# A change to a kernel

A Trainium2 kernel in Tile. Each change is traced through the code before it is run; then its result is given, and at the end why.

## The kernel

This version passes the check below. Parts that the changes do not touch are left out, as marked.

~~~python
from contextlib import ExitStack
import concourse.bass as bass
import concourse.tile as tile
from concourse import mybir
from concourse.masks import make_identity
from concourse._compat import with_exitstack
F32 = mybir.dt.float32
F16 = mybir.dt.float16
BF16 = mybir.dt.bfloat16
FP8 = mybir.dt.float8e4
I32 = mybir.dt.int32
I8 = mybir.dt.int8
# ... lines 13 to 18 left out
P = 128
N = 4096
F = 256
NT = N // P
KT = F // P
BT = 4
W = BT * P
NB = NT // BT
JG = 8
NEG_SLOPE = 0.2
SLOPE = 1.0 - NEG_SLOPE
EPS = 1e-5
BANK = 512
SHIFT = 40.0
ONE = 56.0
H4, D4 = 4, 64
C4 = D4 + 1
VW = 2 * C4 * 3
# ... lines 37 to 40 left out
LEAD = 6
MIX = 17
# ... lines 43 to 46 left out
HEADS = (4, 4, 2, 2)
WIDTH = (65, 65, 129, 257)
VALS = tuple(h * w for h, w in zip(HEADS, WIDTH))
LOGS = (3, 3, 2, 1)
EXPS = (1, 1, 0, 0)
TERMS = tuple(a + b for a, b in zip(LOGS, EXPS))
ROW = tuple(v + 2 * t for v, t in zip(VALS, TERMS))
KEXP = 10.0
WHOLE = (0, 0, 3, 1)
# ... lines 56 to 83 left out
def kernel_body(ctx: ExitStack, tc: tile.TileContext, ins: dict, out: bass.AP):
    nc = tc.nc
    const = ctx.enter_context(tc.tile_pool(name="const", bufs=1))
    dram = ctx.enter_context(tc.tile_pool(name="xs", bufs=1, space=DRAM))
    ident = const.tile([P, P], F32, name="ident")
    make_identity(nc, ident)
    shared = {
# ... lines 91 to 93 left out
        "shift1": const.tile([P, 1], F32, name="shift1"),
        "shift2": const.tile([P, 1], F32, name="shift2"),
        "shift3": const.tile([4, 4], F32, name="shift3"),
        "zero": const.tile([4, 4], F32, name="zero"),
# ... lines 98 to 119 left out
class Program:
    def __init__(self, tc, ctx, ins, out, shared):
        self.tc, self.nc, self.ins, self.out, self.shared = tc, tc.nc, ins, out, shared
        self.ctx = ctx
        self.wpool = self.pool("w", 2)
        self.small = self.pool("small", 1)
        self.io = self.pool("pio", 2)
        self.g0 = self.pool("g0", 16)
        self.wp = self.pool("wp", 10)
        self.ld = self.pool("ld", 4)
        self.ep = self.pool("ep", 2)
        self.ptwo = [self.pool(f"ptwo{k}", 2, space=PSUM) for k in range(2)]
        self.pfour = self.pool("pfour", 4, space=PSUM)
        self.banks = self.pfour
    def pool(self, name, bufs, **kw):
        return self.ctx.enter_context(self.tc.tile_pool(name=name, bufs=bufs, **kw))
    @staticmethod
    def bank(pool):
        return pool.tile([P, BANK], F32, name="bank")
    def weights(self, n):
        nc, ins, H = self.nc, self.ins, HEADS[n]
        V = F if n < 3 else 2 * F
        wext = self.wpool.tile([P, KT, 2 * F + 4 * H4], F32, name="wext")
        ablks, nats, brow = [], [], None
        if n < 2:
            nc.sync.dma_start(out=wext[:, :, :F], in_=to_tiles(ins[f"W{n}T"]))
            for k, a in enumerate(("src", "dst")):
                ablk = self.small.tile([P, KT, H4], F32, name=f"ablk{k}")
                nc.vector.memset(ablk, 0.0)
                for h in range(H4):
                    r = slice((h % 2) * D4, (h % 2) * D4 + D4)
                    vec = ins["a0s" if k == 0 else "a0d"][h] if n == 0 else ins["a1"][h, k * D4:(k + 1) * D4]
                    load_vec(nc, ablk[r, h // 2, h:h + 1], vec)
                ablks.append(ablk)
                nats.append(ins[f"W{n}"])
        elif n == 2:
            nc.sync.dma_start(out=wext[:, :, :F], in_=to_tiles(ins["W23T"]))
            for k in range(2):
                ablk = self.small.tile([P, KT, 2], F32, name=f"ablk{k}")
                nc.vector.memset(ablk, 0.0)
                for h in range(2):
                    load_vec(nc, ablk[:, h, h:h + 1], ins["a2"][h, k * P:(k + 1) * P])
                ablks.append(ablk)
                nats.append(ins["W21" if k == 0 else "W22"])
            brow = self.small.tile([1, F + 3 * H], F32, name="brow")
            nc.sync.dma_start(out=brow[:, :F], in_=ins["b23"].rearrange("(o f) -> o f", o=1))
            ones = self.small.tile([1, P], F32, name="ones")
            nc.vector.memset(ones, 1.0)
            self.ones = ones
        else:
            fc = to_tiles(ins["fc3"])
            for k in range(2):
                nc.sync.dma_start(out=wext[:, :, k * F:(k + 1) * F], in_=fc[:, k * KT:(k + 1) * KT, :])
                ablk = self.small.tile([P, KT, 1], F32, name=f"ablk{k}")
                for q in range(KT):
                    load_vec(nc, ablk[:, q, 0:1], ins["a3"][(k * KT + q) * P:(k * KT + q + 1) * P])
                ablks.append(ablk)
                nats.append(ins["W3T"])
        T = TERMS[n]
        def scaled(dst, src, k):
            nc.vector.tensor_scalar(dst[:, k * T:(k + 1) * T], src, SLOPE, None, op0=ALU.mult)
            if k == 1:
                nc.vector.tensor_scalar(dst[:, 2 * T:3 * T], src, NEG_SLOPE, None, op0=ALU.mult)
                if n == 3:
                    nc.vector.tensor_scalar(dst[:, 3 * T:4 * T], src, -NEG_SLOPE, None, op0=ALU.mult)
        for k in range(2):
            nat = self.io.tile([P, KT, F], F32, name="nat")
            nc.sync.dma_start(out=nat, in_=to_tiles(nats[k]))
            for m in range(KT):
                pw = self.bank(self.banks)
                for q in range(KT):
                    nc.tensor.matmul(pw[:, :T], nat[:, q, m * P:(m + 1) * P], ablks[k][:, q, :],
                                     start=(q == 0), stop=(q == KT - 1))
                scaled(wext[:, m, V:], pw[:, :T], k)
            if n == 2:
                bcol = self.small.tile([P, KT], F32, name=f"bcol{k}")
                for q in range(KT):
                    load_vec(nc, bcol[:, q:q + 1], ins["b21" if k == 0 else "b22"][q * P:(q + 1) * P])
                pb = self.bank(self.banks)
                for q in range(KT):
                    nc.tensor.matmul(pb[:1, :T], bcol[:, q:q + 1], ablks[k][:, q, :],
# ... lines 201 to 249 stand in the diff
            return ctx.enter_context(tc.tile_pool(name=name, bufs=bufs))
        cst, rawp, mkp, ohp = pool("icst", 1), pool("raw", 4), pool("imk", 2), pool("oh", 8)
        wk, cmp_ = pool("iwk", 2), pool("cm", 3)
        iotaI = wk.tile([P, WMAX], I32, name="iotaI", bufs=1)
        nc.gpsimd.iota(iotaI, pattern=[[1, WMAX]], base=1, channel_multiplier=0)
        iota = cst.tile([P, WMAX], F16, name="iota")
        nc.vector.tensor_copy(iota, iotaI)
        node = cst.tile([P, NT], I32, name="node")
        nc.gpsimd.iota(node, pattern=[[P, NT]], base=0, channel_multiplier=1)
        dig = cst.tile([P, NT, 4], FP8, name="dig")
        nc.vector.memset(dig, 0.0)
        for k, sh in enumerate((8, 4, 0)):
            d = cst.tile([P, NT], I32, name=f"d{k}")
            nc.vector.tensor_scalar(d, node, sh, 15, op0=ALU.logical_shift_right, op1=ALU.bitwise_and)
            nc.vector.tensor_copy(dig[:, :, k], d, saturate=False)
        digw = dig.rearrange("p j c -> p (j c)").bitcast(I32)
        ones = cst.tile([P, P], BF16, name="ones")
        nc.vector.memset(ones, 1.0)
        tri = cst.tile([P, P], BF16, name="tri")
        nc.gpsimd.affine_select(out=tri, in_=ones, pattern=[[1, P]], compare_op=ALU.is_gt, fill=0.0,
                                base=0, channel_multiplier=-1)
        bt = cst.tile([P, BT, NT], BF16, name="bt")
        tot = cst.tile([P, BT], BF16, name="tot")
        nc.gpsimd.affine_select(out=tot, in_=ones[:, :BT], pattern=[[-NT, BT]], compare_op=ALU.is_ge, fill=0.0,
                                base=0, channel_multiplier=1)
# ... lines 275 to 277 left out
        nc.vector.tensor_copy(bt, full.to_broadcast([P, BT, NT]))
        nc.gpsimd.affine_select(out=bt[:, :, :MIX], in_=bt[:, :, :MIX], pattern=[[NT, BT], [1, MIX]],
                                compare_op=ALU.is_gt, fill=0.0, base=0, channel_multiplier=-1)
        nc.vector.tensor_scalar(bt[:, :, MIX:], bt[:, :, MIX:], -1.0, None, op0=ALU.mult)
        nc.gpsimd.affine_select(out=bt[:, :, MIX:], in_=bt[:, :, MIX:], pattern=[[-NT, BT], [-1, NT - MIX]],
                                compare_op=ALU.is_ge, fill=0.0, base=-MIX, channel_multiplier=1)
# ... lines 284 to 287 left out
        for j in range(NT):
            m = 0
            while m < NT:
# ... lines 291 to 294 left out
                while e < NT and e != j and WINDOW[e, j] == WINDOW[m, j]:
                    e += 1
                a, n = WINDOW[m, j]
                nc.gpsimd.memset(lo[:, m:e, j], a * P - 1.0 - (CAP if j >= MIX else 0))
                nc.gpsimd.memset(wid[:, m:e, j], float(n * P))
                m = e
        total = cst.tile([P, NT], F32, name="total")
        bad = cst.tile([P, BT, NT], F32, name="bad")
        nc.vector.memset(bad, 0.0)
        class Block:
            def __init__(self, blk):
                self.blk = blk
                self.mk = mkp.tile([P, NT, BT, MC], U8, name="mk")
                self.red = wk.tile([P, BT, NT], F32, name="red")
            def prepare(self, part):
# ... lines 310 to 312 left out
                q0, q1 = part * JG, (part + 1) * JG
                for q in range(q0, q1, 2):
                    raw = rawp.tile([P, 2, W], I32, name="raw")
                    nc.sync.dma_start(out=raw, in_=ins["adjB"][blk, :, q:q + 2, :])
                    src = raw.rearrange("p j (t i) -> p j t i", t=BT)
                    nc.scalar.activation(mk[:, q:q + 2, :, :P], src, AF.Copy, scale=EDGE)
                nc.vector.tensor_copy(mkw[:, q0:q1, :, P // 4:],
                                      digw[:, q0:q1].rearrange("p (j t o) -> p j t o", t=1, o=1)
                                      .to_broadcast([P, JG, BT, 1]))
                nc.vector.tensor_reduce(self.red[:, :, q0:q1].rearrange("p t j -> p j t"),
                                        mkw[:, q0:q1, :, :P // 4], AX.X, ALU.max)
                if part == BT - 1:
                    self.places()
            def places(self):
                blk = self.blk
                if blk >= NB - max(WHOLE):
                    nc.sync.dma_start(out=shared["maskW"][blk], in_=self.mk)
# ... lines 330 to 333 left out
                pt = prog.bank(prog.pfour)
# ... lines 335 to 347 left out
                nc.vector.tensor_tensor(here, here, hit, op=ALU.mult)
                nc.vector.tensor_copy(total[:, ms], pq[:, P:P + BT])
                for col in (wid[:, ms, :], None):
                    off = wk.tile([P, BT, NT], F32, name="off")
                    if col is None:
# ... lines 353 to 357 left out
            def pack(self, it):
                m, mk = self.blk * BT + it, self.mk
                cm = cmp_.tile([P, NP, P], U8, name="cm")
                nc.scalar.copy(cm[:, FRONT, :], mk[:, m, it, :P])
                order = [j for j in range(NT) if j != m]
                touches = {}
                for j in order:
                    a, n = WINDOW[m, j]
                    for k in range(a, a + n):
                        touches.setdefault(k // 3, []).append((j, k))
                accs = {}
                for j in order:
# ... lines 370 to 373 left out
                    for k in range(a, a + n):
                        b, s = divmod(k, 3)
                        if b not in accs:
                            accs[b] = prog.bank(prog.pfour)
                        nc.tensor.matmul(accs[b][:, s * MC:(s + 1) * MC], oh[:, (k - a) * P:(k - a + 1) * P],
                                         mk[:, j, it, :].bitcast(FP8), start=touches[b][0] == (j, k),
                                         stop=touches[b][-1] == (j, k), skip_group_check=True)
                        if touches[b][-1] == (j, k):
                            e = min(3, NG - 3 * b)
                            got = accs[b][:, :e * MC].rearrange("p (s c) -> p s c", c=MC)
                            o = 3 * b + (3 * b >= FRONT)
                            nc.scalar.activation(cm[:, o:o + e, :], got[:, :, :P], AF.Copy, scale=EDGE / 2.0)
                            nc.scalar.copy(self.num[:, it, 3 * b:3 * b + e, :], got[:, :, P:])
                nc.sync.dma_start(out=shared["maskC"][m], in_=cm)
                num = self.num[:, it]
                t = wk.tile([P, NG], F32, name="t")
                nc.vector.scalar_tensor_tensor(t, num[:, :, 0], 16.0, num[:, :, 1], op0=ALU.mult, op1=ALU.add)
                nc.vector.scalar_tensor_tensor(t, t, 16.0, num[:, :, 2], op0=ALU.mult, op1=ALU.add)
                nc.vector.tensor_scalar(shared["idx"][:, m, :FRONT], t[:, :FRONT], float(MIX * P - 1), None, op0=ALU.min)
                nc.vector.tensor_scalar(shared["idx"][:, m, FRONT:], t[:, FRONT:], float(N - 1), None, op0=ALU.min)
        prog = self
        block = Block(0)
        for part in range(BT):
            block.prepare(part)
            yield
        for blk in range(NB):
            following = Block(blk + 1) if blk + 1 < NB else None
            for it in range(BT):
                block.pack(it)
                if following is not None:
                    following.prepare(it)
                yield
            block = following
        col = wk.tile([P, 2], F32, name="col", bufs=1)
        nc.vector.tensor_reduce(col[:, 0:1], bad.rearrange("p m j -> p (m j)"), AX.X, ALU.max)
        nc.vector.tensor_scalar(total, total, float(CAP), None, op0=ALU.is_gt)
        nc.vector.tensor_reduce(col[:, 1:2], total, AX.X, ALU.max)
        nc.vector.tensor_tensor(col[:, 0:1], col[:, 0:1], col[:, 1:2], op=ALU.max)
        pf = self.bank(self.pfour)
        nc.tensor.transpose(pf[:1, :P], col[:, 0:1], shared["ident"])
        worst = wk.tile([1, 1], F32, name="worst", bufs=1)
        nc.vector.tensor_reduce(worst, pf[:1, :P], AX.X, ALU.max)
        nc.vector.tensor_copy(shared["flag"], worst)
    def run(self):
        ins, nc = self.ins, self.nc
        w0 = self.weights(0)
# ... lines 420 to 434 stand in the diff
                    next(lists)
                layer.part(m, 1)
            for _ in lists:
                pass
        self.g1 = self.pool("g1", 14)
        self.bk, self.vp, self.dp = self.pool("bk", 1), self.pool("vp", 6), self.pool("dp", 6)
        self.mwp = self.pool("mwp", 2)
        for n in (1, 2, 3):
            following = Layer(self, n)
            layer.close(following)
# ... lines 445 to 450 stand in the diff
        self.slots = {}
        self.accs = None
    def place(self, pos):
        L, n = self.layer, self.layer.n
        per = 1 if n == 3 else 2
        s = pos // per
        if s not in self.slots:
            pool = L.prog.g1 if n == 3 and pos >= HALF else L.prog.g0
            self.slots[s] = pool.tile([P, 2 * ROW[0]], F32, name="G")
        c = (pos % per) * ROW[n]
        return self.slots[s][:, c:c + ROW[n]]
    def load(self, half):
        L, m, n = self.layer, self.m, self.layer.n
        prog, nc, sh = L.prog, L.nc, L.shared
        if half == 0:
            self.S = prog.ld.tile([P, H4, P], F32, name="S")
            nc.sync.dma_start(out=self.S[:, :TERMS[n]], in_=sh["e"][n][m].partition_broadcast(P))
            self.mk = prog.ld.tile([P, NP, P], U8, name="mk")
            nc.sync.dma_start(out=self.mk, in_=sh["maskC"][m])
        else:
            self.y = L.load_x(m)
        for pos in range(HALF * half, HALF * (half + 1)):
            if pos == FRONT:
                nc.sync.dma_start(out=self.place(pos), in_=sh["v"][n][m * P:(m + 1) * P, :])
                continue
            t = pos - (pos > FRONT)
            nc.gpsimd.indirect_dma_start(
                out=self.place(pos), out_offset=None, in_=sh["v"][n][:NODES[t], :],
                in_offset=bass.IndirectOffsetOnAxis(ap=sh["idx"][:, m, t:t + 1], axis=0))
    def half(self, half):
        L, n, nc = self.layer, self.layer.n, self.layer.nc
        prog, sh, S = L.prog, L.shared, self.S
        H, Wd, V, T, A = HEADS[n], WIDTH[n], VALS[n], TERMS[n], LOGS[n]
        if self.accs is None:
            pool = prog.ptwo[1 if n == 3 and self.m % 2 else 0]
            self.accs = [prog.bank(pool) for _ in range(2 if n == 3 else 1)]
        accs = self.accs
        G = [self.place(half * HALF + k) for k in range(HALF)]
        mh = self.mk[:, half * HALF:(half + 1) * HALF, :]
        w = [prog.wp.tile([P, HALF, P], F32, name="w") for _ in range(H)]
        def d(k, h):
            return G[k][:, V + T + h:V + T + h + 1]
        if n == 3:
            for k in range(HALF):
                nc.scalar.activation(w[0][:, k, :], S[:, 0, :], AF.Relu, bias=d(k, 0))
            nc.scalar.activation(w[1], w[0], AF.Exp, scale=-1.0)
            nc.vector.tensor_tensor(w[1], w[1], mh, op=ALU.mult)
            nc.scalar.activation(w[0], w[0], AF.Exp, bias=sh["shift2"])
            nc.vector.tensor_tensor(w[0], w[0], mh, op=ALU.mult)
            heads = (1, 0)
        else:
            for h in range(A, T):
                for k in range(HALF):
                    nc.vector.tensor_scalar(w[h][:, k, :], S[:, h, :], d(k, h), LEAST, op0=ALU.mult, op1=ALU.max)
                nc.vector.tensor_tensor(w[h], w[h], mh, op=ALU.mult)
            for h in range(A):
                for k in range(HALF):
                    nc.scalar.activation(w[h][:, k, :], S[:, h, :], AF.Exp, bias=d(k, h))
                nc.vector.scalar_tensor_tensor(w[h], w[h], LEAST, mh, op0=ALU.max, op1=ALU.mult)
            heads = list(range(A, H)) + list(range(A))
        for h in heads:
            for k in range(HALF):
                pos = half * HALF + k
                how = dict(start=pos == 0 and (n == 3 or h == heads[0]), stop=pos == NP - 1, skip_group_check=True)
                v = G[k][:, h * Wd:(h + 1) * Wd]
                if n < 2:
                    nc.tensor.matmul(accs[0][:Wd, h * P:(h + 1) * P], v, w[h][:, k, :], **how)
# ... lines 518 to 532 stand in the diff
        self.layer.finish(self.m, self.accs[-1], self.y, z)
class Layer:
    def __init__(self, prog, n):
        self.prog, self.n, self.nc, self.shared = prog, n, prog.nc, prog.shared
        self.count = NT - WHOLE[n] * BT
        self.tiles = {}
        self.loaded = set()
# ... lines 540 to 546 stand in the diff
        return self.tiles[m]
    def load(self, m, half):
# ... lines 549 to 559 stand in the diff
            self.used += 1
        if self.used == self.total:
            next(self.units, None)
# ... lines 563 to 602 stand in the diff
            following.load(3, 0)
    def whole_rows(self):
        n, nc, prog, sh = self.n, self.nc, self.prog, self.shared
        H, Wd, T = HEADS[n], WIDTH[n], TERMS[n]
        groups = [range(H)] if n < 3 else [(0,), (1,)]
        for blk in range(NB - WHOLE[n], NB):
            tiles = range(blk * BT, (blk + 1) * BT)
            S = prog.bk.tile([P, T, BT, P], F32, name="Sw")
            for it, m in enumerate(tiles):
                nc.sync.dma_start(out=S[:, :, it, :], in_=sh["e"][n][m].partition_broadcast(P))
            zs = [None] * BT
            for heads in groups:
                accs = [prog.bank(prog.pfour) for _ in range(BT)]
                c0, c1 = heads[0] * Wd, (heads[-1] + 1) * Wd
                vs, mws = {}, {}
                def fetch(j):
                    if j >= NT:
                        return
                    if j % JG == 0:
                        mws[j] = prog.mwp.tile([P, JG, BT, MC], U8, name="mw")
                        nc.sync.dma_start(out=mws[j], in_=sh["maskW"][blk, :, j:j + JG])
                    vs[j] = prog.vp.tile([P, c1 - c0], F32, name="vw")
                    nc.sync.dma_start(out=vs[j], in_=sh["v"][n][j * P:(j + 1) * P, c0:c1])
                for j in range(4):
                    fetch(j)
                for j in range(NT):
                    fetch(j + 4)
                    mj = mws[j - j % JG][:, j % JG, :, :P]
                    v = vs.pop(j)
                    for h in heads:
                        p = prog.dp.tile([P, BT, P], F32, name="pw")
                        d = sh["d"][n][:, j, h if n < 3 else 0:h + 1 if n < 3 else 1]
                        if n < 3:
                            nc.scalar.activation(p, S[:, h], AF.Exp, bias=d)
                            nc.vector.scalar_tensor_tensor(p, p, LEAST, mj, op0=ALU.max, op1=ALU.mult)
                        else:
                            nc.scalar.activation(p, S[:, 0], AF.Relu, bias=d)
                            if h == 0:
                                nc.scalar.activation(p, p, AF.Exp, bias=sh["shift2"])
                            else:
                                nc.scalar.activation(p, p, AF.Exp, scale=-1.0)
                            nc.vector.tensor_tensor(p, p, mj, op=ALU.mult)
                        c = h * Wd - c0
                        for it in range(BT):
                            nc.tensor.matmul(accs[it][:, c:c + Wd], p[:, it, :], v[:, c:c + Wd],
                                             start=(j == 0 and h == heads[0]), stop=(j == NT - 1),
                                             skip_group_check=True)
                    yield
                if n == 3 and heads[0] == 0:
                    for it in range(BT):
                        zs[it] = self.positive(accs[it], whole=True)
            for it, m in enumerate(tiles):
                y = self.load_x(m)
# ... lines 656 to 662 stand in the diff
        self.nc.sync.dma_start(out=y, in_=src[m * P:(m + 1) * P, :])
        return y
    def norm(self, y):
        nc, ep = self.nc, self.prog.ep
        st = ep.tile([P, 6], F32, name="st")
        nc.vector.bn_stats(st, y)
        mv = ep.tile([P, 2], F32, name="mv")
        nc.vector.bn_aggr(mv, st)
        v = ep.tile([P, 1], F32, name="v")
        nc.vector.tensor_scalar(v, mv[:, 1:2], EPS, None, op0=ALU.add)
        b = ep.tile([P, 1], I32, name="b")
        nc.vector.tensor_scalar(b, v.bitcast(I32), 1, None, op0=ALU.logical_shift_right)
        nc.vector.tensor_scalar(b, b, -1.0, float(0x5F3759DF), op0=ALU.mult, op1=ALU.add)
        r = b.bitcast(F32)
        u = ep.tile([P, 1], F32, name="u")
        for _ in range(3):
            nc.vector.scalar_tensor_tensor(u, r, v, r, op0=ALU.mult, op1=ALU.mult)
            nc.vector.tensor_scalar(u, u, -0.5, 1.5, op0=ALU.mult, op1=ALU.add)
            nc.vector.tensor_tensor(r, r, u, op=ALU.mult)
        nc.vector.tensor_scalar(y, y, mv[:, 0:1], r, op0=ALU.subtract, op1=ALU.mult)
    def positive(self, acc, whole=False):
        nc, D, Wd = self.nc, WIDTH[3] - 1, WIDTH[3]
        rec = self.prog.ep.tile([P, 1], F32, name="recp")
        nc.vector.reciprocal(rec, acc[:, D:Wd])
        pool = self.prog.bk if whole else self.prog.ep
        z = pool.tile([P, F], F32, name="zw", bufs=BT) if whole else pool.tile([P, F], F32, name="z")
        nc.scalar.activation(z, acc[:, :D], AF.Copy, scale=rec)
        return z
    def finish(self, m, acc, y, z):
        n, nc, ep = self.n, self.nc, self.prog.ep
        H, Wd, V = HEADS[n], WIDTH[n], VALS[n]
        D = Wd - 1
        rec = ep.tile([P, H4], F32, name="rec")
        if n < 3:
            z = ep.tile([P, F], F32, name="z")
            a = acc[:, :V].rearrange("p (h c) -> p h c", h=H)
            r = rec[:, :H].rearrange("p (h o) -> p h o", o=1)
            nc.vector.reciprocal(r, a[:, :, D:])
            nc.vector.tensor_tensor(z.rearrange("p (h c) -> p h c", h=H), a[:, :, :D],
                                    r.to_broadcast([P, H, D]), op=ALU.mult)
            nc.vector.tensor_tensor(y, y, z, op=ALU.add)
        else:
            nc.vector.reciprocal(rec[:, 0:1], acc[:, D:Wd])
            nc.vector.tensor_scalar(rec[:, 0:1], rec[:, 0:1], -1.0, None, op0=ALU.mult)
            nc.vector.scalar_tensor_tensor(z, acc[:, :D], rec[:, 0:1], z, op0=ALU.mult, op1=ALU.add)
            e = ep.tile([P, F], F32, name="e")
            nc.vector.tensor_scalar(e, z, 0.0, None, op0=ALU.min)
            nc.scalar.activation(e, e, AF.Exp)
            nc.vector.scalar_tensor_tensor(y, z, 0.0, y, op0=ALU.max, op1=ALU.add)
            nc.vector.scalar_tensor_tensor(y, e, -1.0, y, op0=ALU.add, op1=ALU.add)
        self.norm(y)
        dst = self.prog.out if n == 3 else self.shared["x"][n + 1]
        nc.sync.dma_start(out=dst[m * P:(m + 1) * P, :], in_=y)
@with_exitstack
def dense_layers(ctx: ExitStack, tc: tile.TileContext, ins: dict, out: bass.AP, ident):
    nc = tc.nc
    const = ctx.enter_context(tc.tile_pool(name="dconst", bufs=1))
    wpool = ctx.enter_context(tc.tile_pool(name="w", bufs=2))
    once = ctx.enter_context(tc.tile_pool(name="once", bufs=1))
    srows = ctx.enter_context(tc.tile_pool(name="srows", bufs=5))
    small = ctx.enter_context(tc.tile_pool(name="small", bufs=1))
    node = ctx.enter_context(tc.tile_pool(name="node", bufs=2))
    vpool = ctx.enter_context(tc.tile_pool(name="v", bufs=1))
    mkpool = ctx.enter_context(tc.tile_pool(name="mk", bufs=6))
    work = ctx.enter_context(tc.tile_pool(name="work", bufs=3))
    mpool = ctx.enter_context(tc.tile_pool(name="m", bufs=3))
    xio = ctx.enter_context(tc.tile_pool(name="xio", bufs=2))
    dram = ctx.enter_context(tc.tile_pool(name="dxs", bufs=1, space=DRAM))
    pacc = ctx.enter_context(tc.tile_pool(name="pacc", bufs=6, space=PSUM))
    pmisc = ctx.enter_context(tc.tile_pool(name="pmisc", bufs=2, space=PSUM))
    ones = const.tile([1, P], F32, name="ones")
    nc.vector.memset(ones, 1.0)
# ... lines 735 to 739 left out
    vD = [None, dram.tile([H4, P, NT, VW], BF16, name="v1"),
# ... lines 741 to 755 left out
    def weights_heads4(wT, nat, src, dst):
        wext = wpool.tile([P, KT, F + 8], F32, name="wext")
# ... lines 758 to 771 left out
    def weights2():
        H = 2
        wext = wpool.tile([P, KT, F + 8], F32, name="wext")
        nc.sync.dma_start(out=wext[:, :, :F], in_=to_tiles(ins["W23T"]))
        brow = small.tile([1, F + 2 * H], F32, name="brow")
# ... lines 777 to 792 left out
    def weights3():
        wext = once.tile([P, KT, 2 * F + 2], F32, name="wext3")
# ... lines 795 to 803 left out
    class Nodes:
        def __init__(self, n, weights):
            self.n = n
            self.H = (4, 4, 2, 1)[n]
            self.wext, self.brow = weights
            H = self.H
            self.d = node.tile([P, NT, 4], F32, name="d")
            self.e = node.tile([P, NT, 4], F32, name="e")
            self.g = node.tile([P, NT, 4], F32, name="g")
            if n == 0:
                self.home()
        def home(self):
# ... lines 816 to 824 left out
            last = NT - BT
# ... lines 826 to 831 left out
        def project(self, x, blk):
            n, H = self.n, self.H
            stay = n == 0 or blk == NB - 1
            sblk = xio.tile([P, 4, BT], F32, name="sblk")
            for it in range(BT):
                j = blk * BT + it
                pt = psum_misc()
                for k in range(KT):
                    nc.tensor.transpose(pt[:, k * P:(k + 1) * P], x[:, it, k * P:(k + 1) * P], ident)
                xT = xio.tile([P, KT, P], F32, name="xT")
                nc.scalar.copy(xT, pt[:, :F].rearrange("p (k i) -> p k i", k=KT))
                def product(c0, c1):
                    pp = psum_misc()
                    for k in range(KT):
                        nc.tensor.matmul(pp[:, :c1 - c0], xT[:, k, :], self.wext[:, k, c0:c1],
                                         start=(k == 0), stop=(k == KT - 1 and self.brow is None))
                    if self.brow is not None:
                        nc.tensor.matmul(pp[:, :c1 - c0], ones, self.brow, start=False, stop=True)
                    return pp
                if n < 2:
                    pp = product(0, F + 2 * H)
                    self.terms(pp[:, F:F + H], pp[:, F + H:F + 2 * H], sblk, j, it)
                    self.split(pp, j, stay)
                elif n == 2:
                    pp = product(0, F + 2 * H)
                    self.terms(pp[:, F:F + H], pp[:, F + H:F + 2 * H], sblk, j, it)
                    t, jt = divmod(j, 16)
                    dst = self.v[t][:, jt, :] if stay else xio.tile([P, 258], F32, name="st")
# ... lines 860 to 864 left out
                else:
                    t, jt = divmod(j, 16)
                    for sign in range(2):
                        pp = product(0 if sign == 0 else 2 + F, 2 + F if sign == 0 else 2 + 2 * F)
                        c0 = 2 if sign == 0 else 0
# ... lines 870 to 872 left out
                        dst = self.v[tt][:, jt, :] if stay else xio.tile([P, F + 1], F32, name="st")
# ... lines 874 to 877 left out
            tiles = slice(blk * BT, (blk + 1) * BT)
            if n < 2:
                nc.scalar.activation(self.g[:, tiles, :], sblk.rearrange("p h t -> p t h"), AF.Exp, scale=-SLOPE)
            elif n == 2:
                nc.scalar.activation(self.e[:, tiles, :H], self.d[:, tiles, :H], AF.Exp, scale=NEG_SLOPE,
                                     bias=self.cshift(NEG_SLOPE))
            else:
                nc.scalar.activation(self.e[:, tiles, 0], self.d[:, tiles, 0], AF.Exp, scale=NEG_SLOPE,
                                     bias=self.cshift(NEG_SLOPE))
                nc.scalar.activation(self.e[:, tiles, 1], self.d[:, tiles, 1], AF.Exp, scale=NEG_SLOPE,
                                     bias=self.cshift(-NEG_SLOPE))
# ... lines 889 to 901 left out
        def terms(self, s, d, sblk, j, it):
            n, H = self.n, self.H
# ... lines 904 to 912 left out
        def split(self, pp, j, stay):
            V = xio.tile([P, H4, 2, C4], F32, name="V")
# ... lines 915 to 928 left out
            else:
                st = xio.tile([P, H4, VW], BF16, name="st")
                nc.scalar.copy(st.rearrange("p h (c a) -> p h a c", a=3), parts)
                nc.sync.dma_start(out=vD[self.n][:, :, j, :].rearrange("h p c -> p h c"), in_=st)
    def masks(n, blk):
        tiles = []
# ... lines 935 to 962 left out
    def norm(y):
        mv = xio.tile([P, BT, 2], F32, name="mv")
        for it in range(BT):
            st = xio.tile([P, 6], F32, name="bst")
# ... lines 967 to 974 left out
    def attend_bits(nodes, blk, h, mk, sb, y):
        accs = [pacc.tile([P, BANK], F32, name="acc") for _ in range(BT)]
# ... lines 977 to 1007 left out
        rec = xio.tile([P, BT], F32, name="rec")
# ... lines 1009 to 1012 left out
    def attend_weights(nodes, blk, v, mk, sb):
# ... lines 1014 to 1016 left out
        accs = [pacc.tile([P, BANK], F32, name="acc") for _ in range(-(-BT // per))]
# ... lines 1018 to 1031 left out
        slots = [accs[it // per][:, (it % per) * w:(it % per + 1) * w] for it in range(BT)]
        rec = xio.tile([P, BT], F32, name="rec")
        for b, acc in enumerate(accs):
# ... lines 1035 to 1038 left out
    def layer(nodes, following):
        n = nodes.n
        nxt = following() if following is not None else None
# ... lines 1042 to 1087 left out
def kernel(**inputs):
# ... lines 1089 to 1116 left out
    arrays, ins = {}, {}
    for name, v in laid.items():
        v = _np.ascontiguousarray(v)
        arrays[f"in_{name}_dram"] = v
        ins[name] = nc.dram_tensor(f"in_{name}_dram", v.shape, _mybir.dt.from_np(v.dtype),
# ... lines 1122 to 1127 left out
~~~

## The check

Each version is built for the chip and then run in the instruction-level simulator with its race detector on. The run must end, and the outputs must be finite and agree with the reference within bounds. A version can fail by a data race, a semaphore race, a deadlock, NaN or inf, wrong values, a read of memory that it has not written, or a refusal by the build. The simulator fills memory that was never written with NaN and refuses most reads of bytes that still belong to an earlier tile. Tile gives a tile its slot at its first write; tiles of one tag take their slots in the order in which the code first writes them, while other ready work may be reordered; a deadlock over slots is found when the kernel is built. The race detector takes semaphore waits and drains, with what follows from them, as order. Queue order serves between TensorE's matmuls and transposes, except in the row-tile case below; on another engine it does not order a compute instruction's write after an earlier compute instruction's read, whatever the distance. It also counts as data races, when nothing orders them, two engines on one PSUM bank and 32-partition quadrant, reads included; two matmuls from different row tiles of one tiling mode into one bank and quadrant; and two Pool instructions in which different Q7 cores both read or both write the same 16 partitions, the cores being counted from each operand's start partition. A wait on an engine's compute instruction covers its earlier compute instructions. Most reads of SBUF or PSUM bytes last written under another tensor's name are refused, padding included.

## Change 1, to the kernel above

~~~diff
--- before.py
+++ after.py
@@ -201,49 +201,6 @@
                                      start=(q == 0), stop=(q == KT - 1))
                 scaled(brow[:, V:], pb[:1, :T], k)
         return wext, brow
-    def project(self, n, weights, x, m):
-        nc, H, D = self.nc, HEADS[n], WIDTH[n] - 1
-        wext, brow = weights
-        V = F if n < 3 else 2 * F
-        pt = self.bank(self.banks)
-        for k in range(KT):
-            nc.tensor.transpose(pt[:, k * P:(k + 1) * P], x[:, k * P:(k + 1) * P], self.shared["ident"])
-        xT = self.io.tile([P, KT, P], F32, name="xT")
-        nc.scalar.copy(xT, pt[:, :F].rearrange("p (k i) -> p k i", k=KT))
-        def product(c0, c1):
-            pp = self.bank(self.banks)
-            for k in range(KT):
-                nc.tensor.matmul(pp[:, :c1 - c0], xT[:, k, :], wext[:, k, c0:c1],
-                                 start=(k == 0), stop=(k == KT - 1 and brow is None))
-            if brow is not None:
-                nc.tensor.matmul(pp[:, :c1 - c0], self.ones, brow, start=False, stop=True)
-            return pp
-        T, A = TERMS[n], LOGS[n]
-        row = self.io.tile([P, ROW[n]], F32, name="row")
-        vals = row[:, :VALS[n]].rearrange("p (h c) -> p h c", h=H)
-        terms = row[:, VALS[n]:].rearrange("p (k t) -> p k t", k=2)
-        if n < 3:
-            prods = [(product(0, V + 2 * T + H), 0, H)]
-        else:
-            prods = [(product(0, F), 0, 1), (product(F, 2 * F + 2 * T + H), 1, 2)]
-        sc = prods[-1][0][:, F:]
-        nc.scalar.activation(vals[:, :, D:], sc[:, 2 * T:2 * T + H].rearrange("p (h o) -> p h o", o=1), AF.Exp)
-        st = sc[:, :2 * T].rearrange("p (k t) -> p k t", k=2)
-        nc.vector.tensor_copy(terms[:, :, :A], st[:, :, :A])
-        if WHOLE[n]:
-            nc.vector.tensor_copy(self.shared["d"][n][:, m, :], st[:, 1, :])
-        if EXPS[n]:
-            nc.scalar.activation(terms[:, :, A:], st[:, :, A:], AF.Exp, bias=self.shared["shift1"])
-        for pp, h0, h1 in prods:
-            nc.vector.tensor_tensor(vals[:, h0:h1, :D], pp[:, :F].rearrange("p (h c) -> p h c", h=h1 - h0),
-                                    vals[:, h0:h1, D:].to_broadcast([P, h1 - h0, D]), op=ALU.mult)
-        nc.sync.dma_start(out=self.shared["v"][n][m * P:(m + 1) * P, :], in_=row)
-        pe = self.bank(self.banks)
-        nc.tensor.transpose(pe[:T, :P], terms[:, 0, :], self.shared["ident"])
-        erow = self.io.tile([4, P], F32, name="erow")
-        shift = self.shared["shift3"] if n < 3 else self.shared["zero"]
-        nc.scalar.activation(erow[:T, :], pe[:T, :P], AF.Identity, bias=shift[:T, A:A + 1])
-        nc.sync.dma_start(out=self.shared["e"][n][m], in_=erow[:T, :])
     def lists(self, ctx):
         tc, nc, ins, shared = self.tc, self.nc, self.ins, self.shared
         def pool(name, bufs):
@@ -420,15 +377,18 @@
         layer = Layer(self, 0)
         with ExitStack() as ctx:
             lists = self.lists(ctx)
-            xin = ctx.enter_context(self.tc.tile_pool(name="xin", bufs=3))
-            for m in range(NT):
-                if m < BT:
+            xin = ctx.enter_context(self.tc.tile_pool(name="xin", bufs=4))
+            line = []
+            for m in range(NT + 5):
+                if m < BT or (m % BT == 0 and m < (LEAD + 1) * BT):
                     next(lists)
-                elif m % BT == 0 and m < (LEAD + 1) * BT:
-                    next(lists)
-                x = xin.tile([P, F], F32, name="x")
-                nc.sync.dma_start(out=x, in_=ins["x"][m * P:(m + 1) * P, :])
-                self.project(0, w0, x, m)
+                if m < NT:
+                    x = xin.tile([P, F], F32, name="x")
+                    nc.sync.dma_start(out=x, in_=ins["x"][m * P:(m + 1) * P, :])
+                    line.append(Projection(self, 0, w0, x, m, (self.ptwo[0], self.ptwo[1], self.pfour)))
+                for k, step in enumerate(Projection.STEPS):
+                    if 0 <= m - k < NT:
+                        step(line[m - k])
             for m in range(NT):
                 layer.part(m, 0)
                 if m + LEAD < NT:
@@ -445,6 +405,65 @@
             following.steps()
             layer = following
         layer.close(None)
+class Projection:
+    def __init__(self, prog, n, weights, x, m, banks=None):
+        self.prog, self.n, self.weights, self.x, self.m = prog, n, weights, x, m
+        self.nc, self.shared = prog.nc, prog.shared
+        self.banks = banks or (prog.banks,) * 3
+    def transpose(self):
+        self.pt = self.prog.bank(self.banks[0])
+        for k in range(KT):
+            self.nc.tensor.transpose(self.pt[:, k * P:(k + 1) * P], self.x[:, k * P:(k + 1) * P],
+                                     self.shared["ident"])
+    def copy(self):
+        self.xT = self.prog.io.tile([P, KT, P], F32, name="xT")
+        self.nc.scalar.copy(self.xT, self.pt[:, :F].rearrange("p (k i) -> p k i", k=KT))
+    def multiply(self):
+        nc, n, H, T = self.nc, self.n, HEADS[self.n], TERMS[self.n]
+        wext, brow = self.weights
+        def product(c0, c1):
+            pp = self.prog.bank(self.banks[1])
+            for k in range(KT):
+                nc.tensor.matmul(pp[:, :c1 - c0], self.xT[:, k, :], wext[:, k, c0:c1],
+                                 start=(k == 0), stop=(k == KT - 1 and brow is None))
+            if brow is not None:
+                nc.tensor.matmul(pp[:, :c1 - c0], self.prog.ones, brow, start=False, stop=True)
+            return pp
+        if n < 3:
+            self.prods = [(product(0, F + 2 * T + H), 0, H)]
+        else:
+            self.prods = [(product(0, F), 0, 1), (product(F, 2 * F + 2 * T + H), 1, 2)]
+    def row(self):
+        nc, n, sh = self.nc, self.n, self.shared
+        H, D, T, A, m = HEADS[n], WIDTH[n] - 1, TERMS[n], LOGS[n], self.m
+        row = self.prog.io.tile([P, ROW[n]], F32, name="row")
+        vals = row[:, :VALS[n]].rearrange("p (h c) -> p h c", h=H)
+        self.terms = row[:, VALS[n]:].rearrange("p (k t) -> p k t", k=2)
+        sc = self.prods[-1][0][:, F:]
+        nc.scalar.activation(vals[:, :, D:], sc[:, 2 * T:2 * T + H].rearrange("p (h o) -> p h o", o=1), AF.Exp)
+        st = sc[:, :2 * T].rearrange("p (k t) -> p k t", k=2)
+        nc.vector.tensor_copy(self.terms[:, :, :A], st[:, :, :A])
+        if WHOLE[n]:
+            nc.vector.tensor_copy(sh["d"][n][:, m, :], st[:, 1, :])
+        if EXPS[n]:
+            nc.scalar.activation(self.terms[:, :, A:], st[:, :, A:], AF.Exp, bias=sh["shift1"])
+        for pp, h0, h1 in self.prods:
+            nc.vector.tensor_tensor(vals[:, h0:h1, :D], pp[:, :F].rearrange("p (h c) -> p h c", h=h1 - h0),
+                                    vals[:, h0:h1, D:].to_broadcast([P, h1 - h0, D]), op=ALU.mult)
+        nc.sync.dma_start(out=sh["v"][n][m * P:(m + 1) * P, :], in_=row)
+    def edge(self):
+        self.pe = self.prog.bank(self.banks[2])
+        self.nc.tensor.transpose(self.pe[:TERMS[self.n], :P], self.terms[:, 0, :], self.shared["ident"])
+    def store(self):
+        n, nc, T = self.n, self.nc, TERMS[self.n]
+        erow = self.prog.io.tile([4, P], F32, name="erow")
+        shift = self.shared["shift3"] if n < 3 else self.shared["zero"]
+        nc.scalar.activation(erow[:T, :], self.pe[:T, :P], AF.Identity, bias=shift[:T, LOGS[n]:LOGS[n] + 1])
+        nc.sync.dma_start(out=self.shared["e"][n][self.m], in_=erow[:T, :])
+    STEPS = (transpose, copy, multiply, row, edge, store)
+    def all(self):
+        for step in self.STEPS:
+            step(self)
 class RowTile:
     def __init__(self, layer, m):
         self.layer, self.m = layer, m
@@ -518,15 +537,18 @@
                 else:
                     a = accs[h][:, :Wd] if n == 3 else accs[0][:, h * Wd:(h + 1) * Wd]
                     nc.tensor.matmul(a, w[h][:, k, :], v, **how)
+    def copy(self):
+        L = self.layer
+        if L.n < 2:
+            self.aT = L.prog.ep.tile([C4, H4, P], F32, name="aT")
+            L.nc.scalar.copy(self.aT, self.accs[0][:C4, :].rearrange("p (h i) -> p h i", h=H4))
     def back(self):
-        L, nc = self.layer, self.layer.nc
+        L = self.layer
         if L.n >= 2:
             return
-        aT = L.prog.ep.tile([C4, H4, P], F32, name="aT")
-        nc.scalar.copy(aT, self.accs[0][:C4, :].rearrange("p (h i) -> p h i", h=H4))
         acc = L.prog.bank(L.prog.ptwo[1])
         for h in range(H4):
-            nc.tensor.transpose(acc[:, h * C4:(h + 1) * C4], aT[:, h, :], L.shared["ident"][:C4, :C4])
+            L.nc.tensor.transpose(acc[:, h * C4:(h + 1) * C4], self.aT[:, h, :], L.shared["ident"][:C4, :C4])
         self.accs = [acc]
     def finish(self):
         z = self.layer.positive(self.accs[0]) if self.layer.n == 3 else None
@@ -540,7 +562,7 @@
         self.units = self.whole_rows()
         self.total = WHOLE[n] * NT * (1 if n < 3 else 2)
         self.used = 0
-        self.nxt = None
+        self.nxt = self.proj = self.stored = None
     def tile(self, m):
         if m not in self.tiles:
             self.tiles[m] = RowTile(self, m)
@@ -549,11 +571,13 @@
         if m < self.count and (m, half) not in self.loaded:
             self.loaded.add((m, half))
             self.tile(m).load(half)
-    def project(self, m):
-        if self.n < 3 and m >= 0:
-            t = self.tiles.pop(m)
-            self.prog.banks = self.prog.ptwo[1] if self.n in (0, 2) else self.prog.pfour
-            self.prog.project(self.n + 1, self.nxt, t.y, m)
+    def set_banks(self):
+        self.prog.banks = self.prog.ptwo[1] if self.n in (0, 2) else self.prog.pfour
+    def projection(self, m):
+        if self.n == 3 or m < 0:
+            return None
+        self.set_banks()
+        return Projection(self.prog, self.n + 1, self.nxt, self.tiles.pop(m).y, m)
     def whole(self, step):
         while self.used < self.total and self.used < self.total * (step + 1) / (2 * self.count - 4):
             next(self.units)
@@ -563,40 +587,71 @@
     def part(self, m, part):
         if part == 0:
             if m == 2 and self.n < 3:
-                self.prog.banks = self.prog.ptwo[1] if self.n in (0, 2) else self.prog.pfour
+                self.set_banks()
                 self.nxt = self.prog.weights(self.n + 1)
             for q in (m, m + 1):
                 for half in range(2):
                     self.load(q, half)
+            self.proj = self.projection(m - 2)
+            if self.proj is not None:
+                self.proj.transpose()
             if self.tile(m).accs is None:
                 self.tile(m).half(0)
-            self.project(m - 2)
+            if self.stored is not None:
+                self.stored.store()
+                self.stored = None
+            if self.proj is not None:
+                self.proj.copy()
+            if m >= 1:
+                self.tile(m - 1).copy()
+            if self.proj is not None:
+                self.proj.multiply()
             if m >= 1:
                 self.tile(m - 1).back()
+            self.whole(2 * m)
         else:
             self.tile(m).half(1)
+            if self.proj is not None:
+                self.proj.row()
             if m >= 1:
                 self.tile(m - 1).finish()
-        self.whole(2 * m + part)
+            if self.proj is not None:
+                self.proj.edge()
+                self.stored = self.proj
+            self.whole(2 * m + 1)
     def steps(self):
         for m in range(self.count):
             for part in range(2):
                 self.part(m, part)
     def close(self, following):
         last = self.count - 1
-        self.project(last - 1)
+        if self.stored is not None:
+            self.stored.store()
+        proj = self.projection(last - 1)
+        if proj is not None:
+            proj.transpose()
         if following is not None:
             following.load(0, 0)
             if self.n < 2:
                 following.tile(0).half(0)
+        if proj is not None:
+            proj.copy()
+        self.tile(last).copy()
+        if proj is not None:
+            proj.multiply()
         self.tile(last).back()
+        if proj is not None:
+            proj.row()
         self.tile(last).finish()
         if self.n == 2:
             following.tile(0).half(0)
+        if proj is not None:
+            proj.edge()
+            proj.store()
         for _ in self.units:
             pass
-        self.project(last)
         if following is not None:
+            self.projection(last).all()
             for m in (1, 2):
                 following.load(m, 0)
             following.tile(1).half(0)
@@ -656,7 +711,7 @@
                 self.finish(m, accs[it], y, zs[it])
                 if n < 3:
                     prog.banks = prog.ptwo[1]
-                    prog.project(n + 1, self.nxt, y, m)
+                    Projection(prog, n + 1, self.nxt, y, m).all()
     def load_x(self, m):
         y = self.prog.ld.tile([P, F], F32, name="y", bufs=6)
         src = self.prog.ins["x"] if self.n == 0 else self.shared["x"][self.n]
~~~

### Trace

1. Hunks, in order.
 - `Program.project` is removed. Its body becomes class `Projection` with six steps: transpose (`pt`), copy (`xT`), multiply (`pp`), row (`row`), edge (`pe`), store (`erow`).
 - `run`: layer 0's projections become a six-stage pipeline over `NT + 5` trips. `xin` goes to 4 slots. Banks are `ptwo[0]`, `ptwo[1]`, `pfour`.
 - `RowTile.copy` is split out of `back`; the `aT` tag in `ep` is unchanged.
 - `Layer` gains `proj`, `stored`, `set_banks` and `projection`.
 - `part`: transpose, copy and multiply go to part 0, row and edge to part 1, store to the next part 0. `whole` is called at the end of each part, inside the spread-out projection.
 - `close`: the same interleaving.
 - `whole_rows`: calls `Projection(...).all()`.

2. Names and operands. `STEPS` is a tuple of plain functions, called as `step(line[m - k])`, which works. No instance attribute is called `row`, `copy` or `edge`, so no method is hidden. `nxt` is set at `m == 2` before `self.projection(m - 2)` first returns an object. Engines and operands equal those of the removed code: PSUM is read by `nc.scalar` and `nc.vector` only, and matmuls write PSUM.

3. Layer 0 pipeline, trip 10: transpose(10), copy(9), multiply(8), row(7), edge(6), store(5).
 - `ptwo[0]`, 2 slots: `pt(10)` takes the slot of `pt(8)`, copied in trip 9.
 - `ptwo[1]`: `pp(8)` takes that of `pp(6)`, read by row(6) in trip 9.
 - `xT`, 2 slots: 9 and 8 live, 7 multiplied in trip 9. `row`, 2 slots: 7 and 6 live, 5 transposed by edge(5) in trip 9.
 - First trips: `0 <= m - k < NT` skips missing tiles. Trip 36 only runs store(31). Every tile meets all six steps.

4. Does `next(lists)` at trip 8 block on `pfour`? `pe(3)` was written in trip 7 and store(3) comes after `pack` in the code. `pack` may want all four banks, while `pe(3)` holds one. Store(3) needs only `pe(3)` and an `erow` slot. No earlier `erow` is unwritten at that point, and `pack` writes no `erow`. So store(3) is ready work and can go ahead. No cycle exists here.

5. Layers 0 and 1, middle part. In layer 0 `prog.banks` is `ptwo[1]`. First writes there run `pt`, `pp`, `acc` (from `back`), `pe`.
 - `pt(m)` meets at most the pending `pe`; two slots suffice.
 - `stored.store()` and `proj.copy()` free both before `pp`.
 - `pp` and `acc` fill both; row and finish free them before `pe`.
 - Layer 1 uses `pfour` for the projection and `ptwo[1]` for `acc`, which has more room. `WHOLE` is 0 for both, so `whole` does nothing.

6. DRAM order in `close`. `following.load(0, 0)` now precedes the `row` write of tile `last - 1`. Is that tile gathered? `idx[:, m, :FRONT]` is capped at `MIX * P - 1`, tile 16 at most, and `last - 1` is 30, 30 or 18. The values of `NODES` and `HALF` are left out. In the old order the load already preceded tile `last`. No fault can be shown from the printed lines.

7. Row inputs: `y` has 6 slots. At part (m,0) the tiles m-2 to m+1 are live, four in all, plus one for a whole row. That fits. `tiles.pop(m - 2)` follows `finish` of that tile in part (m-1, 1).

8. Layer 2, banks. `set_banks` gives `ptwo[1]`, 2 slots. The projection is for layer 3, so `self.prods = [(product(0, F), 0, 1), (product(F, 2 * F + 2 * T + H), 1, 2)]`: two banks at once. After `proj.multiply()` in part 0 both slots of `ptwo[1]` hold products. Their readers are in `proj.row()`, in part 1. Between them stands `self.whole(2 * m)`.

9. When does `whole` reach a projection of its own? `count` = 32 - 12 = 20, `total` = 3·32 = 96, and the limit is 96·(step+1)/36.
 - Step 11: the limit is exactly 32, so `used` ends at 32, with the generator stopped at block 0's last `yield`.
 - Step 12: the limit is 34.67, so call 33 runs block 0's tail: `load_x`, `finish`, then `Projection(prog, n + 1, self.nxt, y, m).all()` for tiles 20 to 23.
 - Step 12 is `2 * m` with m = 6, that is, part 0, with `proj` = tile 4 holding both products.
 - Call 65 likewise falls in step 24, since step 23 ends at exactly 64: part (12,0).

10. Can reordering save it? Tile 20's `pt` needs a slot of `ptwo[1]`. Both belong to tile 4's products, freed only by tile 4's `row()`. That step's `nc.scalar.activation(vals[:, :, D:], ...)` and `tensor_tensor` write its tile of tag `row` in `pio`. In code order tile 20's `row` tile is first written before tile 4's, because `whole(12)` comes before part 1. First writes within a tag keep code order, so tile 4's `row` write waits for tile 20's. Tile 20's `row` write needs its own product, then its `xT`, then its `pt`, then a slot of `ptwo[1]`. The cycle closes: tile 20 `pt` → tile 4 products → tile 4 `row` → tile 20 `row` → tile 20 `pt`. The two free-looking slots of tag `row` do not help, since order, not space, holds tile 4 back.

11. Could one product's slot come free earlier? `pp` for 0..F is read only by the `tensor_tensor` in `row()`, into the same `row` tile; the second is read by the activation, which also writes it. `WHOLE[3]` is 1, so `tensor_copy` into `sh["d"]` reads the second too, but not as that product's last read. Neither is released.

12. The third tail: `used` reaches 96 at step 35, part (17,1), with `pe` of tile 15 pending in `stored`. One slot of `ptwo[1]` is left, and tile 28 needs two products at once. The pending store's `erow` follows tile 28's `erow` in code order. This is a second cycle of the same kind, later in the code.

13. Weighing. Layer 0's pipeline and layers 0 and 1 hold together by their slots. The remaining risk in step 6 is not decided by a printed line. The cycle of step 10 holds on every schedule that keeps first writes of a tag in code order, and it stands in layer 2 at part (6,0). It is a slot deadlock, expected when the kernel is built, before any value or race is looked at. The forecast is a deadlock.

Verdict before the run: it deadlocks (chance of passing: 4 in 100).

### Result

The version deadlocked.

~~~text
DeadlockException: Deadlock detected!
Tile y_23631 (needed by I-23632, InstDMACopy from kernel.py::718) is waiting for a slot of tag 'y' (without tag= or offset=, a tile's tag is its name) of pool 'ld' (bufs=6); all of that tag's slots are held by y_22919, y_23166, y_23405, y_23478, y_23529, y_23580.
Tile bank_23506 (needed by I-23507, InstMatmult from kernel.py::416) is waiting for a slot of tag 'bank' (without tag= or offset=, a tile's tag is its name) of pool 'ptwo1' (bufs=2); all of that tag's slots are held by bank_23472, bank_23475.
Tile z_24799 (needed by I-24801, InstTensorTensor from kernel.py::756) is waiting for a slot of tag 'z' (without tag= or offset=, a tile's tag is its name) of pool 'ep' (bufs=2); all of that tag's slots are held by z_23634, z_24550.
Tile G_25131 (needed by I-25134, InstDMACopy from kernel.py::496) is waiting for a slot of tag 'G' (without tag= or offset=, a tile's tag is its name) of pool 'g0' (bufs=16); all of that tag's slots are held by G_24631, G_24638, G_24645, G_24652, G_24659, G_24666, G_24673, G_24878, G_24885, G_24892, G_24899, G_24906, G_24913, G_24920, G_25117, G_25124.
Tile bank_24930 (needed by I-24949, InstMatmult from kernel.py::539) is waiting for a slot of tag 'bank' (without tag= or offset=, a tile's tag is its name) of pool 'ptwo0' (bufs=2); all of that tag's slots are held by bank_24418, bank_24683.
Tile S_26362 (needed by I-26363, InstDMACopy from kernel.py::486) is waiting for a slot of tag 'S' (without tag= or offset=, a tile's tag is its name) of pool 'ld' (bufs=4); all of that tag's slots are held by S_25113, S_25601, S_25848, S_26097.
Tile rec_25215 (needed by I-25217, InstReciprocal from kernel.py::755) is waiting for a slot of tag 'rec' (without tag= or offset=, a tile's tag is its name) of pool 'ep' (bufs=2); all of that tag's slots are held by rec_24798, rec_25057.
[cut]
~~~

## Trying a fix

Steps 8 to 10 found it: `bank_23506` is the first whole-row `pt`, and `bank_23472` and `bank_23475` are the two products held until `row()`. `y_23631` is the tail's fourth `y`, a consequence. Step 12's pending `pe` needs the same cure. The message is cut.

~~~diff
--- before.py
+++ after.py
@@ -609,5 +609,6 @@
             if m >= 1:
                 self.tile(m - 1).back()
-            self.whole(2 * m)
+            if self.proj is None:
+                self.whole(2 * m)
         else:
             self.tile(m).half(1)
@@ -616,8 +617,8 @@
             if m >= 1:
                 self.tile(m - 1).finish()
+            self.whole(2 * m + 1)
             if self.proj is not None:
                 self.proj.edge()
                 self.stored = self.proj
-            self.whole(2 * m + 1)
     def steps(self):
         for m in range(self.count):
~~~

All three tails now fall between `row()` and `edge()`, in parts (6,1), (12,1) and (17,1). Both slots of `ptwo[1]` are then releasable, and no `pe` or `store` is pending. One `row` slot stays held; the tail can cycle through the other. Three live `y` tiles leave three slots. The catch-up in `whole` keeps the total at 96. The left-out `NODES` and a fault hidden behind the deadlock remain risks. Chance of passing: 87 in 100.

The patched version passed the check.

The run confirms that the version builds and stays correct once the unit generator runs after `row()` and before `edge()`; it was not run on a chip. The patch cures the fault. It gives up the whole-row units of layer 2's part 0 from m = 2 on, which now follow in part 1; the projection's split stays. The move of `self.whole(2 * m + 1)` ahead of `edge()`, meant for step 12's cycle, was not tested alone.

## Why change 1 failed

The rule that decides the case is that first writes within a tag keep code order, so a free slot of tag `row` does not help a tile whose turn comes later; the check states it. Before the change `project` ran whole in one call, so `whole` never fell between the products and their `row`. With the patch the products are read, in code order, before the generator can start a projection of its own.

On a chip. The build stops while the instructions are being ordered, so no program exists and nothing reaches a chip.

The trace in hindsight. The cause is the one reported, as far as the printed message goes: it shows the two products holding both slots and the transpose that waits. That tile 4's `row` waits behind tile 20's follows from the code and the stated order of first writes; the printed part of the message does not list it. Steps 8 to 10 decided it: two products in two slots, call 33 at part (6,0), and the code order of tag `row`; recounted, 96·12/36 = 32 and 96·13/36 = 34.67 hold.

Step 7 is false in "plus one for a whole row": the message shows three, beside those likely of tiles 5, 6 and 7, with a fourth waiting. This is no separate fault, since those slots wait on the blocked transposes.

Step 12's second cycle, at part (17,1), was not shown by a run of its own. The patched version lacks it, because the third tail comes before `edge()` and leaves no `pe` pending.

Steps 4 and 6 rest on left-out lines. The pass of the patched version, whose layer 0 pipeline and order of loads in `close` are unchanged, shows no fault there in the check.

To carry over. When a routine is split into stages with other code between them, here a generator call, list the slots held there and the tags first written after it, and check whether that code needs one of those slots and also first writes one of those tags.
